# A change to a kernel

A Trainium2 kernel in raw Bass. Each change is traced through the code before it is run; then its result is given, and at the end why.

## The inputs

From the reference program:

~~~python
kernel_name = 'mk_flamingo_gated_d4_seqx_r4_d1a5c8'
~~~

The reference program's inputs, by name, type and shape:

~~~text
x: float32 [2, 1024, 256]
ctx_1024: float32 [2, 64, 256]
fside_BxS2_0: float32 [2, 64]
mask_BxSxS2_ik1: int32 [2, 1024, 64]
g_xattn: float32 [4]
g_ffn: float32 [4]
L0_xattn_Wq: float32 [256, 256]
L0_xattn_Wk: float32 [256, 256]
L0_xattn_Wv: float32 [256, 256]
L0_xattn_Wo: float32 [256, 256]
L0_ffn_Wg: float32 [8, 256]
L0_ffn_W1: float32 [8, 256, 1024]
L0_ffn_b1: float32 [8, 1024]
L0_ffn_W2: float32 [8, 1024, 256]
L0_ffn_b2: float32 [8, 256]
L1_xattn_Wq: float32 [256, 256]
L1_xattn_Wk: float32 [256, 256]
L1_xattn_Wv: float32 [256, 256]
L1_xattn_Wo: float32 [256, 256]
L1_ffn_ln1_w: float32 [256]
L1_ffn_ln2_w: float32 [256]
L1_ffn_Wq: float32 [256, 256]
L1_ffn_bq: float32 [256]
L1_ffn_Wk: float32 [256, 64]
L1_ffn_bk: float32 [64]
L1_ffn_Wv: float32 [256, 64]
L1_ffn_bv: float32 [64]
L1_ffn_qn_w: float32 [16]
L1_ffn_kn_w: float32 [16]
L1_ffn_Wg: float32 [16, 16]
L1_ffn_bg: float32 [16]
L1_ffn_Wo: float32 [256, 256]
L1_ffn_bo: float32 [256]
L1_ffn_Wr: float32 [256, 8]
L1_ffn_br: float32 [8]
L1_ffn_W1: float32 [8, 256, 1024]
L1_ffn_b1: float32 [8, 1024]
L1_ffn_W2: float32 [8, 512, 256]
L1_ffn_b2: float32 [8, 256]
L2_xattn_Wq: float32 [256, 256]
L2_xattn_bq: float32 [256]
L2_xattn_Wk: float32 [256, 256]
L2_xattn_bk: float32 [256]
L2_xattn_Wv: float32 [256, 256]
L2_xattn_bv: float32 [256]
L2_ffn_weight_q: int8 [256, 256]
L2_ffn_weight_scale: float32 [256]
L2_ffn_bias: float32 [256]
L3_xattn_ln_media_w: float32 [256]
L3_xattn_ln_media_b: float32 [256]
L3_xattn_ln_lat_w: float32 [256]
L3_xattn_ln_lat_b: float32 [256]
L3_xattn_Wq: float32 [256, 512]
L3_xattn_Wk: float32 [256, 512]
L3_xattn_Wv: float32 [256, 512]
L3_xattn_Wout: float32 [512, 256]
L3_ffn_gate_w: float32 [16, 256]
L3_ffn_w1: float32 [16, 128, 256]
L3_ffn_w2: float32 [16, 256, 128]
L3_ffn_sfc1: float32 [512, 256]
L3_ffn_sfc2: float32 [512, 256]
L3_ffn_sfc3: float32 [256, 512]
~~~

## The kernel

This version passes the check below. Parts that the changes do not touch are left out, as marked.

~~~python
from contextlib import ExitStack
import numpy as np
import concourse.bass as bass
from concourse import mybir
ALU = mybir.AluOpType
ACT = mybir.ActivationFunctionType
AX = mybir.AxisListType
F32 = mybir.dt.float32
F32R = mybir.dt.float32r
BF16 = mybir.dt.bfloat16
I32 = mybir.dt.int32
U32 = mybir.dt.uint32
I8 = mybir.dt.int8
NT = 16
# ... lines 15 to 35 left out
class Engine:
    def __init__(self, sem):
        self.sem, self.n, self.queue, self.seen = sem, 0, [], {}
    def wait(self, *marks):
        for m in marks:
            if m is None:
                continue
            if isinstance(m, list):
                self.wait(*m)
                continue
            sem, v = m
            if self.seen.get(sem.name, 0) < v:
                self.seen[sem.name] = v
                self.queue.append(lambda e, sem=sem, v=v: e.wait_ge(sem, v))
    def op(self, fn, *marks):
        self.wait(*marks)
        self.n += 1
        self.queue.append(lambda e: fn(e).then_inc(self.sem, 1))
        return (self.sem, self.n)
    def step(self, fn, *marks):
        self.wait(*marks)
        self.queue.append(fn)
    def dma(self, lot, fn, *marks):
        self.wait(*marks)
        lot.n += 16
        self.queue.append(lambda e: fn(e).then_inc(lot.sem, 16))
# ... lines 62 to 70 left out
def bc(ap, axis, n):
    v = ap.unsqueeze(axis)
    shape = list(v.shape)
    shape[axis] = n
    return v.broadcast_to(shape)
def build(nc, d, out):
    with ExitStack() as ctx:
# ... lines 78 to 80 left out
        psum = ctx.enter_context(nc.psum_tensor("psum", [128, 8, 512], F32))
# ... lines 82 to 87 left out
        PE, ACTE, DVE, POOL, SP = (Engine(sem(n)) for n in ("pe", "act", "dve", "pool", "sp"))
# ... lines 89 to 93 left out
        def rview(off, *dims):
            return view(off, *dims, mem=rounded)
        def view(off, *dims, mem=arena):
            n = int(np.prod(dims))
            v = mem[:, off:off + n]
            if len(dims) == 1:
                return v
            names = "abcdef"[:len(dims)]
            return v.rearrange(f"p ({' '.join(names)}) -> p {' '.join(names)}",
                               **{k: s for k, s in zip(names, dims)})
        X = view(0, NT, 256)
        XN = view(4096, NT, 256)
        oXT, oAW, oW, oR, oC = 8192, 12288, 16384, 32768, 49152
        XT = view(oXT, 2, 2048)
# ... lines 108 to 126 left out
        ident, ones = cst("ident"), cst("ones")
        bank_free = [None] * 8
        def mm(o, l, r, start, stop):
            return lambda e: e.matmul(o, l, r, start=start, stop=stop, skip_group_check=True)
        def group(items, *marks):
            PE.wait(*marks)
            for f in items[:-1]:
                PE.step(f)
            return PE.op(items[-1])
# ... lines 136 to 150 left out
        for buf, rows in ((xb0, RXA), (xb1, NB1 * 128), (xb3, NB3 * 128)):
# ... lines 152 to 163 left out
        DVE.wait(t_c)
        ACTE.wait(t_c)
        PE.wait(t_c)
        POOL.wait(t_c)
# ... lines 168 to 170 left out
        DVE.wait(t_tg, t_onb, t_idb)
        PE.wait(t_onb)
# ... lines 173 to 177 left out
        def layernorm(src, dst, marks, n=1, lag=1, eps=1e-5):
# ... lines 179 to 204 left out
        def to_xt(src, marks, banks=(6, 7), cols=None, war=None, dst=XT, then=None):
            done = []
            for i in range(NT // 2):
                b = banks[i % len(banks)]
                pt = psum[:, b, :].rearrange("p (t k q) -> p t k q", t=2, k=2)
                fs = []
# ... lines 211 to 218 left out
                else:
                    for k in range(2):
                        m2 = ACTE.op(lambda e, ov=ov, pt=pt, k=k: e.activation(
                            ov[:, :, k, :], pt[:, :, k, :], ACT.Identity, bias=cols[1][:, k:k + 1],
                            scale=cols[0][:, k:k + 1]), m, war)
# ... lines 224 to 253 left out
        SMX = view(oR + 7520, 8)
        SSM = view(oR + 7528, 8)
        SRC_ = view(oR + 7536, 8)
        RC = view(oR + 7544, 2, 16)
        def xattn(L, entry):
# ... lines 259 to 263 left out
            fs = [mm(kp[:, 128 * o:128 * o + 128], Wt[:, 1, k, 128 * o:128 * o + 128], ctxT[:, k, :], k == 0, k == 1)
# ... lines 265 to 281 left out
            fs = [mm(vp[64 * h:64 * h + 64, b, :], ctxT[:, k, 64 * b:64 * b + 64], Wt[:, 2, k, :], k == 0, k == 1)
# ... lines 283 to 287 left out
            for h in range(2):
                for b in range(2):
                    ov = VP[64 * h:64 * h + 64, b, :, 16 * h:16 * h + 16]
                    iv = vp[64 * h:64 * h + 64, b, :].rearrange("p (q h c) -> p q h c", h=2, c=16)[:, :, h, :]
                    if L == 2:
                        bv = sml("bvb")[64 * h:64 * h + 64, :].rearrange("p (q h c) -> p q h c", h=2, c=16)[:, :, h, :]
                        t_v = DVE.op(lambda e, ov=ov, iv=iv, bv=bv: e.tensor_tensor(ov, iv, bv, ALU.add), m, mo)
                    else:
                        t_v = DVE.op(lambda e, ov=ov, iv=iv: e.tensor_copy(ov, iv), m, mo)
            b_[1] = t_v
            tN = normed(1 if L == 0 else 0)
            tT = to_xt(xn, tN)
            t_q = []
            for c in range(4):
                for o in range(2):
# ... lines 303 to 305 left out
                    if L == 2:
                        m = ACTE.op(lambda e, b=b, o=o, c=c: e.activation(
                            qT[:, o, 512 * c:512 * c + 512], psum[:, b, :], ACT.Identity,
                            bias=sml("bqc")[:, o:o + 1]), m, entry)
# ... lines 310 to 314 left out
            ON = view(oXT, 2, 256)
            OT = view(oXT + 512, 2, 2, 128)
            marks = {}
            def normalise(t, bank, m):
                pv = psum[:, bank, 0:272].rearrange("p (q n) -> p q n", q=8)
                rc = RC[:, t % 2, :].rearrange("p (q h) -> p q h", h=2)
                m1 = DVE.op(lambda e: e.reciprocal(rc, pv[:, :, 32:34]), m)
# ... lines 322 to 343 left out
            if L == 0:
# ... lines 345 to 347 left out
                def weigh(b, q):
# ... lines 349 to 353 left out
                    m1 = DVE.op(lambda e: e.tensor_reduce(SMX[:, q:q + 1], psum[:, bk:bk + 2, :], AX.XY, ALU.max,
                                                          negate=True), m)
                    b_[bk] = b_[bk + 1] = t_e[b, q] = ACTE.op(lambda e: e.activation(
                        ET[:, q, :].rearrange("p (a n) -> p a n", a=2), psum[:, bk:bk + 2, :], ACT.Exp,
                        bias=SMX[:, q:q + 1], accum_out=SSM[:, q:q + 1]), m1, entry, l_z.all() if b else None)
                def scale_v(b):
                    _, SSM, SRC = SMS[b]
# ... lines 361 to 383 left out
            EV = view(oR + 12288, 2, 8, 128)
# ... lines 385 to 392 left out
            tE, tEV, tn, to, tm, ts = {}, {}, {}, {}, {}, {}
# ... lines 394 to 397 left out
            def mask_top(t):
# ... lines 399 to 401 left out
                m1 = DVE.op(lambda e: e.tensor_tensor(
# ... lines 403 to 413 left out
            def turn(t):
                ms = []
                for h in range(2):
# ... lines 417 to 420 left out
                    dst = EV[:, t % 2, 4 * h:4 * h + 4, :]
# ... lines 422 to 430 left out
            def value(t):
# ... lines 432 to 452 left out
        def top(Lg, E, K, o, mark):
            LV = Lg
            OH = view(o, E, K * NT)
            EQ = view(o + 512, NT, E)
            ms = []
            M_ = view(o + 1536, 2, NT)
# ... lines 459 to 461 left out
            for k in range(K):
                m1 = DVE.op(lambda e, k=k: e.tensor_reduce(M_[:, k, :], LV, AX.X, ALU.max), m)
# ... lines 464 to 473 left out
        def ranks(OH, E, KT, o, bank, mark):
# ... lines 475 to 479 left out
            R = psum[:, bank, 0:n]
            m = group([mm(R, cst("tri"), ohf, True, False), mm(R, ones, SC, False, True)], m, bank_free[bank])
            return R.rearrange("p (e k) -> p e k", e=E), SC.rearrange("p (e k) -> p e k", e=E), m
        def blocks(SC, E, KT, NB, o, bank, mark):
# ... lines 484 to 492 left out
            m1 = DVE.op(lambda e: e.tensor_tensor(V1, INC, V0, ALU.subtract), m)
# ... lines 494 to 500 left out
        def pick(R, OH, add, E, KT, o, dst, mark, sum_only=False):
# ... lines 502 to 508 left out
        def scatter(buf, src, idx, k, lot_, marks, bound=None):
# ... lines 510 to 522 left out
        def ffn0(entry):
# ... lines 524 to 528 left out
            tT = to_xt(xn, tN, then=then)
# ... lines 530 to 541 left out
            POS, EO, IDF = view(o + 1376, 32), view(o + 1408, 32), view(o + 16200, 2, 32)
            m1 = pick(R, OH, None, 8, 32, o, POS, mr)
# ... lines 544 to 568 left out
            POOL.wait(t_is, l_z.all())
# ... lines 570 to 620 left out
            def up(e_, tx):
                ms = []
                for f in range(8):
# ... lines 624 to 629 left out
                    m2 = ACTE.op(lambda e, f=f, bk=bk, hf=hf: e.activation(
                        hf.rearrange("p (c n) -> p c n", c=2), psum[:, bk:bk + 2, 0:270], ACT.Gelu,
                        bias=sml("b1c")[:, 8 * e_ + f:8 * e_ + f + 1]), m, t_w2.get(e_ - 1), ty.get(("h", f % 2)), m7)
# ... lines 633 to 678 left out
            G = view(o + 1600, 8, 256)
            lg = [lot("lgg") for _ in range(8)]
            tr = {}
            POOL.wait(*[l.all() for l in l_y], t_ig, t_w2[7], ty["b2", 7])
# ... lines 683 to 700 left out
        def ffn1(entry):
# ... lines 702 to 704 left out
            WQ, WO1, WG = view(oA, 2, 384), view(oA + 768, 4, 256), view(oA + 1792, 128)
# ... lines 706 to 723 left out
            QT = view(oW, 16384).bitcast(BF16).rearrange("p (h n) -> p h n", h=16)
            KT = view(o + 12288, 4096).bitcast(BF16).rearrange("p (h n) -> p h n", h=4)
# ... lines 726 to 742 left out
            tT = to_xt(xn, tN)
# ... lines 744 to 748 left out
            def mul_rope(t):
# ... lines 750 to 756 left out
                cs = cst("cos").rearrange("p (t c) -> p t c", c=8)[:, t % 8, :]
                sn = cst("sin").rearrange("p (t c) -> p t c", c=8)[:, t % 8, :]
                w = st.get(("ro", t - 2))
                st["t1", t] = POOL.op(lambda e: e.tensor_tensor(T1[:, s, :].rearrange("p (h c) -> p h c", c=8), x8,
                                                                bc(cs, 1, 40), ALU.mult), m, w)
# ... lines 762 to 843 left out
            OES = [view(o + 4096, 512), view(oA, 512)]
            units = [(b, j, qc, kt) for b in range(2) for j in range(4) for qc in range(2) for kt in range(4 * qc + 4)]
# ... lines 846 to 848 left out
            def score(u):
                b, j, qc, kt = units[u]
# ... lines 851 to 871 left out
            def value(u):
                b, j, qc, kt = units[u]
# ... lines 874 to 881 left out
                if end:
                    m = DVE.op(lambda e: e.tensor_copy(OES[c % 2], psum[:, ob, :]), pv_done[u], proj, mk_.get(("g", c - 2)))
                    later.setdefault(u + 4, []).append(lambda: spread(c, m))
            def spread(c, m):
                ob, OE = 6 + c % 2, OES[c % 2]
                b, j, qc = c // 8, c // 2 % 4, c % 2
                gv = GOT[j // 2][:, j % 2, 1024 * b + 512 * qc:1024 * b + 512 * qc + 512]
                m = group([mm(psum[:, ob, :], cst("sel"), OE, True, True)], m)
                m = DVE.op(lambda e: e.reciprocal(gv, psum[:, ob, :]), m, proj)
                m = mk_["n", c] = DVE.op(lambda e: e.tensor_tensor(gv, OE, gv, ALU.mult), m)
                later.setdefault(now[0] + 3, []).append(lambda: gating(c, m, gv))
            def gating(c, m, gv):
                ob, OE = 6 + c % 2, OES[c % 2]
                m = group([mm(psum[:, ob, :], WG, gv, True, True)], m, t_wq)
                m = bank_free[ob] = ACTE.op(lambda e: e.activation(OE, psum[:, ob, :], ACT.Exp, bias=NBG, scale=-1.0),
                                            m, t_nbg)
                m = DVE.op(lambda e: e.tensor_scalar(OE, OE, 1e30, 1.0, ALU.min, ALU.add), m)
                m = DVE.op(lambda e: e.reciprocal(OE, OE), m)
                m = mk_["g", c] = DVE.op(lambda e: e.tensor_tensor(gv, gv, OE, ALU.mult), m)
                for t in range(8 * (c // 8) + 4 * (c % 2), 8 * (c // 8) + 4 * (c % 2) + 4):
                    t_o[t] = m
            PE.wait(proj)
            for u in range(len(units) + 8):
                now[0] = u
                if u < len(units):
# ... lines 907 to 909 left out
                if 2 <= u <= len(units) + 1:
                    value(u - 2)
            assert not later and len(mk_) == 32
            t_sc = pe_exp[len(units) - 1]
# ... lines 914 to 921 left out
            for g in range(4):
                for t in range(4 * g, 4 * g + 4):
                    bk = 2 + t % 4
                    t_wo = group([mm(psum[:, bk, 0:256], GOT[j // 2][:, j % 2, 128 * t:128 * t + 128], WO1[:, j, :],
# ... lines 926 to 929 left out
                    m = sq_mark[t] = ACTE.op(lambda e, t=t: e.activation(
                        view(o + 12288 + 256 * (t % 2), 256), xn(t), ACT.Square, accum_out=MS[:, t:t + 1]), tb_[t],
# ... lines 932 to 941 left out
            m = DVE.op(lambda e: e.tensor_tensor(BR_, BF_, BH[:, 0, :], ALU.subtract), m)
            m = DVE.op(lambda e: e.tensor_copy(BH[:, 1, :], BR_), m)
            m = DVE.op(lambda e: e.tensor_tensor(BR_, BR_, BH[:, 1, :], ALU.subtract), m)
# ... lines 945 to 948 left out
            PL, then = logits(XT, WR.rearrange("p k e -> p (k e)"), 8, 0, lm, t_wr)
            tT = to_xt(lambda t: H2[:, t, :], tH, then=then)
# ... lines 951 to 959 left out
            m = DVE.op(lambda e: e.tensor_tensor(Lg, PL, bc(sml("brb"), 1, NT), ALU.add), t_lg, tH[15])
# ... lines 961 to 968 left out
            POOL.wait(t_sl, l_z.all())
# ... lines 970 to 974 left out
            W1 = view(oW, 8, 2, 1024)
# ... lines 976 to 981 left out
            def turn(j):
                m = group([lambda e, k=k: e.transpose(psum[:, 0, 128 * k:128 * k + 128],
                                                      XG[:, j % 2, 128 * k:128 * k + 128], ident) for k in range(2)],
                          tg[j], bank_free[0])
                tt[j] = m
                for k in range(2):
                    m2 = ACTE.op(lambda e, k=k: e.activation(XGT[:, j % 2, k, :], psum[:, 0, 128 * k:128 * k + 128],
                                                             ACT.Copy, scale=sml("ln2c")[:, k:k + 1]), m, tu.get(j - 2),
# ... lines 990 to 992 left out
            def up(j):
                bk = 1 + 2 * (j % 2)
                PE.wait(t_er, t_br, tx[j], bank_free[bk], bank_free[bk + 1])
                def first(e):
                    regs[j] = e.value_load(ER[0:1, j:j + 1], min_val=0, max_val=7)
                PE.step(first)
                for c in range(2):
                    fs = [lambda e, c=c: e.matmul(
# ... lines 1001 to 1003 left out
                    for k in range(2):
                        fs.append(lambda e, c=c, k=k: e.matmul(
# ... lines 1006 to 1008 left out
                    tu[j] = group(fs, t_wu[-1])
# ... lines 1010 to 1017 left out
            def lift(j):
                m = group([lambda e, f=f: e.transpose(psum[:, 5, 128 * f:128 * f + 128],
                                                      AC[:, j % 2, 128 * f:128 * f + 128], ident) for f in range(4)],
# ... lines 1021 to 1024 left out
            def down(j):
                bk = 6 + j % 2
                fs = [lambda e: e.matmul(psum[:, bk, 0:256], onb[0:3, :],
                                         B2R[:, bass.ds(regs[j], 1), :].rearrange("p e n -> p (e n)"),
                                         start=True, stop=False, skip_group_check=True)]
                for f in range(4):
                    fs.append(lambda e, f=f: e.matmul(
# ... lines 1032 to 1034 left out
                tyo[j] = group(fs, tat[j], t_w2, bank_free[bk])
                m = ACTE.op(lambda e: e.activation(Y[:, j % 2, :], psum[:, bk, 0:256], ACT.Copy), tyo[j], ty.get(j - 2),
# ... lines 1037 to 1054 left out
            G = view(o, 8, 256)
            lg = [lot("lgg") for _ in range(8)]
            tr = {}
            POOL.wait(*[l.all() for l in l_y], tu[NB1 - 1])
            mg = {}
            def fetch(t):
                mg[t] = gather(yb1, SLI, t, G[:, t % 8, :], lg[t % 8], tr.get(t - 8))
            def combine(t):
                s = t % 8
                m = DVE.op(lambda e: e.tensor_tensor(G[:, s, :], G[:, s, :], xn(t), ALU.add), mg[t], tb_[t])
                tr[t] = DVE.op(lambda e: e.scalar_tensor_tensor(
                    out=xs(t), in0=G[:, s, :], scalar=gate, in1=xs(t), op0=ALU.mult, op1=ALU.add), m)
# ... lines 1067 to 1072 left out
        def ffn2(entry):
# ... lines 1074 to 1079 left out
            AMX, XSC, INV = view(o + 512, NT), view(o + 528, NT), view(o + 544, NT)
            Q1, QH = view(o + 1024, 2, 4, 256), view(o + 3072, 1024).bitcast(BF16).rearrange("p (s n) -> p s n", s=2)
            QTT = view(o + 4096, 4, 128).bitcast(BF16).rearrange("p s (k n) -> p s k n", k=2)
            V = view(o + 4608, 4, 256)
            MAG = 12582912.0
            tN = normed(1)
            st = {}
            def quantise(g):
                c, s = slice(4 * g, 4 * g + 4), g % 2
                q1 = Q1[:, s].rearrange("p t n -> p (t n)")
                m = DVE.op(lambda e: e.tensor_reduce(AMX[:, c], XN[:, c, :], AX.X, ALU.max, apply_absolute_value=True),
# ... lines 1091 to 1093 left out
                for i in range(4):
                    t = 4 * g + i
                    m1 = DVE.op(lambda e, t=t, i=i: e.tensor_scalar(Q1[:, s, i, :], xn(t), INV[:, t:t + 1], MAG, ALU.mult,
                                                                    ALU.add), m, st.get(("q", g - 2)))
                m = DVE.op(lambda e: e.tensor_scalar(q1, q1, MAG, -128.0, ALU.subtract, ALU.max), m1)
                st["q", g] = DVE.op(lambda e: e.tensor_scalar(QH[:, s, :], q1, 127.0, None, ALU.min),
                                    m, st.get(("t", 4 * g - 5)))
            def turn(t):
                g, i, s = t // 4, t % 4, t % 2
                pb = psum[:, s, 0:128].bitcast(BF16)
                m = group([lambda e, k=k: e.transpose(pb[:, 128 * k:128 * k + 128],
                                                      QH[:, g % 2, 256 * i + 128 * k:256 * i + 128 * k + 128], idb)
                           for k in range(2)], st["q", g], bank_free[s])
                st["t", t] = m
                bank_free[s] = st["e", t] = ACTE.op(lambda e: e.activation(
                    QTT[:, t % 4, :, :].rearrange("p k n -> p (k n)"), pb, ACT.Copy), m, st.get(("m", t - 4)), entry)
            def product(t):
                po = psum[:, 2 + t % 4, 0:256]
                m = group([mm(po, QTT[:, t % 4, k, :], WB[:, k, :], k == 0, k == 1) for k in range(2)],
                          st["e", t], t_wb, bank_free[2 + t % 4])
                st["m", t] = m
                bank_free[2 + t % 4] = m = DVE.op(lambda e: e.scalar_tensor_tensor(
                    out=V[:, t % 4, :], in0=po, scalar=XSC[:, t:t + 1], in1=sml("wsb"), op0=ALU.mult, op1=ALU.mult),
                    m, st.get(("x", t - 4)))
                st["b", t] = POOL.op(lambda e: e.tensor_tensor(V[:, t % 4, :], V[:, t % 4, :], sml("q8b"), ALU.add), m)
            def add(t):
                st["x", t] = DVE.op(lambda e: e.scalar_tensor_tensor(
                    out=xs(t), in0=V[:, t % 4, :], scalar=gate, in1=xs(t), op0=ALU.mult, op1=ALU.add), st["b", t])
                put_x(t, st["x", t])
            quantise(0)
            for i in range(NT + 4):
                if i % 4 == 0 and i + 4 < NT:
                    quantise(i // 4 + 1)
                for f, lag in ((turn, 0), (product, 2), (add, 4)):
                    if 0 <= i - lag < NT:
                        f(i - lag)
        def xattn3(entry):
            gate = TG[:, 3:4]
# ... lines 1132 to 1146 stand in the diff
            l_cx = lot("lcx")
            m = SP.dma(l_cx, lambda e: e.dma_start(CN, d["ctx"]), entry)
            m = DVE.op(lambda e: e.bn_stats(ST[:, 0, :], CN), m, tN[15])
            m = DVE.op(lambda e: e.bn_aggr(MV[:, 0, :], ST[:, 0, :]), m)
            m = rstd(0, 1, 1.0, 1e-5, m, MV[:, :, 1], RS)
            m = DVE.op(lambda e: e.tensor_scalar(CN, CN, MV[:, 0, 0:1], RS[:, 0:1], ALU.subtract, ALU.mult), m)
            m_c = group([lambda e, k=k: e.transpose(psum[:, 0, 128 * k:128 * k + 128], CN[:, 128 * k:128 * k + 128], ident)
                       for k in range(2)], m, bank_free[0])
            tN = layernorm_all(xn, xn, tN)
            tT = to_xt(xn, tN, cols=(sml("lwc"), sml("lbc")))
            for k in range(2):
                t_ct = ACTE.op(lambda e, k=k: e.activation(CT[:, k, :], psum[:, 0, 128 * k:128 * k + 128], ACT.Identity,
                                                           bias=sml("mbc")[:, k:k + 1], scale=sml("mwc")[:, k:k + 1]),
                               m_c, entry, tT[15])
            bank_free[0] = t_ct
            marks = {}
            ring = [0]
            side = [0]
            def evac(dst, src, *ms):
                side[0] += 1
# ... lines 1167 to 1239 stand in the diff
                    sv = psum[:, bk:bk + 2, :].rearrange("p a n -> p (a n)")
                    nm = NM[:, g, h:h + 1]
                    m2 = ACTE.op(lambda e: e.activation(P[:, u % 3, 0:1024], sv, ACT.Exp, bias=nm,
                                                        scale=0.125, accum_out=SM[:, g, h:h + 1]),
# ... lines 1244 to 1253 stand in the diff
                        bk = 4 + turns[0] % 2
                        turns[0] += 1
                        rows = 128 if g < 2 else 64
                        m = group([lambda e, i=i, bk=bk, i0=i0, rows=rows: e.transpose(
# ... lines 1258 to 1266 stand in the diff
                            m2 = DVE.op(lambda e, dst=dst, src=src: e.tensor_copy(dst, src), w)
                        bank_free[bk] = m2
                        ms.append(m2)
                    marks["tr", u] = m
                def value(n, i0, i1):
                    h, qc = n % 8, n // 8
                    fs = []
# ... lines 1274 to 1301 stand in the diff
                              marks["on", t], bank_free[7])
                    marks["t2", t] = m
                    bank_free[7] = marks["ott", t] = ACTE.op(lambda e: e.activation(
                        OTT.rearrange("p k n -> p (k n)"), psum[:, 7, :], ACT.Copy), m, marks.get("wo"))
                def out_3(t):
                    m = group([mm(psum[:, 7, 0:256], OTT[:, k, :], WO3[:, k, :], k == 0, k == 3) for k in range(4)],
                              marks["ott", t], bank_free[7])
                    marks["wo"] = m
                    g = 8 * b + t
# ... lines 1311 to 1327 stand in the diff
                        top_of(u - 1)
                    for place in range(3):
                        for p in now:
                            if p[0] == place:
                                p[1](*p[2:])
                        if 2 <= u < 66 and place < 2:
                            turn(u - 2, ((0, 1), (2,))[place])
                        if place == 0 and 1 <= u < 65:
                            weigh(u - 1)
                        if place == 1 and u < 64:
                            score(u)
                        if u >= 65:
                            for f in steps[:2]:
                                f()
                            steps = steps[2:]
                marks = {"pv_all": marks["pv_all"], "wo": marks["wo"], ("t1", -1): marks["t1", 7],
                         ("t2", -1): marks["t2", 7], ("t2", -2): marks["t2", 6]}
            load_w3b(marks["pv_all"])
        def ffn3(entry):
            gate = TG[:, 7:8]
            o = oR
            w1 = view(oW + 4096, 16, 2, 128)
            w2 = view(oW + 8192, 16, 256)
            F1, F2 = view(oW + 12288, 2, 512), view(oW + 13312, 2, 512)
            F3 = view(oW + 14336, 4, 256)
            tN = normed(0)
            lm = [None]
            PL, then = logits(XT, sml("wg3"), 16, 0, lm)
            tT = to_xt(xn, tN, then=then)
            m = lm[0]
            HS = view(o, 4, 2048)
# ... lines 1359 to 1363 left out
            GW = view(oT + 378, 16)
            W12 = view(w + 3456, 2, NT)
            m1 = DVE.op(lambda e: e.tensor_tensor(GW, M_[:, 1, :], M_[:, 0, :], ALU.subtract), m)
            m1 = ACTE.op(lambda e: e.activation(GW, GW, ACT.Exp), m1)
            R, SC, mr = ranks(OH, 16, 32, w, 1, m)
            m2 = DVE.op(lambda e: e.tensor_scalar(W12[:, 0, :], GW, 1.0, None, ALU.add), m1)
# ... lines 1370 to 1378 left out
            POOL.wait(t_sl, l_z.all())
# ... lines 1380 to 1383 left out
            def shared(c):
                for f in range(4):
                    n = 4 * c + f
                    b1, b2 = 2 * (n % 2) + 2, 2 * (n % 2) + 3
                    m1 = group([mm(psum[:, b1, :], F1[:, k, 128 * f:128 * f + 128], XT[:, k, 512 * c:512 * c + 512],
                                   k == 0, k == 1) for k in range(2)], l_w4.all(), tT[4 * c], tT[4 * c + 3],
                               bank_free[b1])
                    m2 = group([mm(psum[:, b2, :], F2[:, k, 128 * f:128 * f + 128], XT[:, k, 512 * c:512 * c + 512],
# ... lines 1392 to 1394 left out
                    m = ACTE.op(lambda e, sv=sv, b1=b1: e.activation(sv, psum[:, b1, :], ACT.Sigmoid), m1,
# ... lines 1396 to 1400 left out
                for t in range(4 * c, 4 * c + 4):
                    bk = 6 + t % 2
                    m1 = group([mm(psum[:, bk, 0:256], HS[:, f, 128 * t:128 * t + 128], F3[:, f, :], f == 0, f == 3)
                                for f in range(4)], m, bank_free[bk])
                    tX[t] = bank_free[bk] = DVE.op(lambda e, t=t, bk=bk: e.scalar_tensor_tensor(
                        out=xs(t), in0=psum[:, bk, 0:256], scalar=gate, in1=xs(t), op0=ALU.mult, op1=ALU.add), m1)
# ... lines 1407 to 1417 left out
            def turn(j):
                bk = j % 2
                m = group([lambda e, k=k: e.transpose(psum[:, bk, 128 * k:128 * k + 128],
                                                      XG[:, j % 4, 128 * k:128 * k + 128], ident) for k in range(2)],
                          tg[j], bank_free[bk])
                tt[j] = m
                bank_free[bk] = tx[j] = ACTE.op(lambda e: e.activation(
                    XGT[:, j % 3, :, :].rearrange("p k n -> p (k n)"), psum[:, bk, 0:256], ACT.Copy),
                    m, tu.get(j - 3), entry)
            def up(j):
                bk = 2 + j % 2
                PE.wait(t_er, tx[j], bank_free[bk], t_w3b)
                def first(e):
                    regs[j] = e.value_load(ER[0:1, j:j + 1], min_val=0, max_val=15)
                PE.step(first)
# ... lines 1433 to 1440 left out
            def down(j):
                bk = 4 + j % 2
                m = group([lambda e: e.transpose(psum[:, bk, 0:128], H[:, j % 2, :], ident)], th[j], bank_free[bk])
# ... lines 1444 to 1447 left out
            def last(j):
# ... lines 1449 to 1453 left out
                bank_free[bk] = m = ACTE.op(lambda e: e.activation(Y[:, j % 3, :], psum[:, bk, 0:256], ACT.Copy),
# ... lines 1455 to 1471 left out
            G = view(oW + 4096, 8, 256)
            lg = [lot("lgg") for _ in range(8)]
            tr, mg = {}, {}
            POOL.wait(*[l.all() for l in l_y], t_w, tu[NB3 - 1])
            def fetch(t):
                for k in range(2):
                    s = (2 * t + k) % 8
                    mg[t, k] = gather(yb3, SLI, NT * k + t, G[:, s, :], lg[s], tr.get(2 * t + k - 8))
            def combine(t):
                for k in range(2):
                    s = (2 * t + k) % 8
                    tX[t] = tr[2 * t + k] = DVE.op(lambda e, k=k, s=s: e.scalar_tensor_tensor(
                        out=xs(t), in0=G[:, s, :], scalar=W12[:, k, t:t + 1], in1=xs(t), op0=ALU.mult, op1=ALU.add),
# ... lines 1485 to 1494 left out
        t_w3a, t_w3b = [], []
        t_wu = []
        def load_w1u(marks):
            for c in range(4):
                m = SP.dma(l_wu, lambda e, c=c: e.dma_start(view(oW + 4096 * c, 4096), d["w1u"][:, 4096 * c:4096 * c + 4096]),
                           marks[c])
            t_wu.append(m)
        def load_w3(mark):
            t_w3a.append(SP.dma(l_w3, lambda e: e.dma_start(view(oW, 4096), d["w3a"]), mark))
        def load_w3b(mark):
            n = 3072
            SP.dma(l_w4, lambda e: e.dma_start(view(oW + 12288, n), d["w3b"][:, 8192:8192 + n]), mark)
            t_w3b.append(SP.dma(l_w5, lambda e: e.dma_start(view(oW + 4096, 8192), d["w3b"][:, 0:8192])))
# ... lines 1508 to 1527 left out
        SP.wait(l_o.all())
        blk = ctx.enter_context(nc.Block())
        @blk.tensor
        def _(e):
            PE.play(e)
# ... lines 1533 to 1544 left out
def constants():
# ... lines 1546 to 1550 left out
    put("ident", np.eye(128))
# ... lines 1552 to 1568 left out
def lay_out(i):
    f = lambda n: np.asarray(i[n])
    tok = lambda a: np.ascontiguousarray(a.reshape(16, 128, -1).transpose(1, 0, 2))
    rows = lambda a, k: np.ascontiguousarray(a.reshape(k, 128, -1).transpose(1, 0, 2))
# ... lines 1573 to 1650 left out
~~~

## The check

Each version is built for the chip and then run in the instruction-level simulator with its race detector on. The run must end, and the outputs must be finite and agree with the reference within bounds. A version can fail by a data race, a semaphore race, a deadlock, NaN or inf, wrong values, a read of memory that it has not written, or a refusal by the build. The simulator fills memory that was never written with NaN and refuses most reads of bytes that still belong to an earlier tile. The race detector takes semaphore waits and drains, with what follows from them, as order. Queue order serves between TensorE's matmuls and transposes, except in the row-tile case below; on another engine it does not order a compute instruction's write after an earlier compute instruction's read, whatever the distance. It also counts as data races, when nothing orders them, two engines on one PSUM bank and 32-partition quadrant, reads included; two matmuls from different row tiles of one tiling mode into one bank and quadrant; and two Pool instructions in which different Q7 cores both read or both write the same 16 partitions, the cores being counted from each operand's start partition. A wait on an engine's compute instruction covers its earlier compute instructions. Most reads of SBUF or PSUM bytes last written under another tensor's name are refused, padding included.

## Change 1, to the kernel above

~~~diff
--- before.py
+++ after.py
@@ -1132,15 +1132,16 @@
             o = oR
             WQ, WK, WV = view(oW, 2, 512), view(oW + 1024, 2, 512), view(oW + 2048, 2, 512)
             WO3 = view(oW + 3072, 4, 256)
-            QT, KT = view(o, 4, 1024), view(o + 4096, 4, 1088)
-            V = view(o + 8448, 9, 512)
-            P = view(o + 13056, 3, 1088)
-            CN = view(o + 13056, 256)
-            PTT = [[view(oW + 4096 + 2048 * (2 * i + g), 4, 512) for g in range(2)] + [view(4096 + 2048 + 512 * i, 1, 512)]
-                   for i in range(3)]
-            CS, CT = view(4096, 4, 512), view(4096 + 3584, 2, 128)
-            OE, ON, OTT = view(oAW, 4, 512), view(oAW + 2048, 2, 512), view(oAW + 3072, 4, 128)
-            MXC, NM, SM, SC_ = (view(oAW + 3584 + 128 * i, NT, 8) for i in range(4))
+            KS, QS = rview(o, 8, 1088), rview(oW + 12288, 2, 8, 256)
+            V, VC = view(o + 8704, 8, 512), view(4096 + 3072, 512)
+            P = view(o + 12800, 3, 1088)
+            CN = view(o + 12800, 256)
+            PTT = [[view(oW + 4096 + 1024 * (2 * i + g), 4, 256) for g in range(2)] + [view(4096 + 2048 + 256 * i, 1, 256)]
+                   for i in range(4)]
+            CS, CT = view(4096, 4, 256), view(4096 + 3584, 2, 128)
+            OE, ON, OTT = view(oAW, 4, 256), view(oAW + 2048, 2, 512), view(oAW + 3072, 4, 128)
+            MXC = view(oAW + 3584, 128)
+            NM, SM, SC_ = (view(oAW + 3584 + 128 * i, NT, 8) for i in range(1, 4))
             N8 = view(oT + 200, 1)
             t_n8 = POOL.op(lambda e: e.memset(N8, -0.125), entry)
             tN = normed(0)
@@ -1167,73 +1168,105 @@
                 if side[0] % 2:
                     return ACTE.op(lambda e: e.activation(dst, src, ACT.Copy), *ms)
                 return DVE.op(lambda e: e.tensor_copy(dst, src), *ms)
-            t_q, t_k, t_v = [], [], []
+            t_k, t_v = [], []
             def project(fs, dst, n_rows, n, lst, *ms):
                 bk = ring[0] % 4
                 ring[0] += 1
                 m = group([f(psum[0:n_rows, bk, 0:n]) for f in fs], *ms, bank_free[bk])
                 bank_free[bk] = evac(dst, psum[0:n_rows, bk, 0:n], m, entry)
                 lst.append(bank_free[bk])
-            def project_qk(b):
+            def halves(bk, n, p, dst, twice):
+                ms = []
+                for a in range(2):
+                    h, src = 2 * p + a, psum[64 * a:64 * a + 64, bk, 0:n]
+                    m = ACTE.op(lambda e, h=h, a=a, src=src: e.activation(dst(0, a, h), src, ACT.Copy), *twice)
+                    ms.append(m)
+                    ms.append(DVE.op(lambda e, h=h, a=a, src=src: e.scalar_tensor_tensor(
+                        out=dst(1, 1 - a, h), in0=src, scalar=1.0, in1=dst(0, a, h), op0=ALU.mult, op1=ALU.subtract),
+                        m, *twice))
+                return ms
+            def project_k(b):
                 tm = [tT[8 * b + i] for i in range(8)]
-                for w, dst, lst in ((WQ, QT, t_q), (WK, KT, t_k)):
-                    for c in range(2):
-                        for h in range(4):
-                            yield lambda w=w, dst=dst, lst=lst, c=c, h=h: project([lambda p, k=k: mm(
-                                p, w[:, k, 128 * h:128 * h + 128],
-                                XT[:, k, 1024 * b + 512 * c:1024 * b + 512 * c + 512], k == 0, k == 1) for k in range(2)],
-                                dst[:, h, 512 * c:512 * c + 512], 128, 512, lst, t_w3a, tm)
-                for h in range(4):
-                    yield lambda h=h: project([lambda p, k=k: mm(
-                        p, WK[:, k, 128 * h:128 * h + 128], CT[:, k, 64 * b:64 * b + 64], k == 0, k == 1)
-                        for k in range(2)], KT[:, h, 1024:1088], 128, 64, t_k, t_ct)
+                for c in range(3):
+                    src, n = (XT[:, :, 1024 * b + 512 * c:1024 * b + 512 * c + 512], 512) if c < 2 else \
+                        (CT[:, :, 64 * b:64 * b + 64], 64)
+                    for p in range(4):
+                        def step(c=c, p=p, src=src, n=n):
+                            bk = ring[0] % 4
+                            ring[0] += 1
+                            m = group([mm(psum[:, bk, 0:n], WK[:, k, 128 * p:128 * p + 128], src[:, k, :], k == 0, k == 1)
+                                       for k in range(2)], t_w3a, tm, t_ct, bank_free[bk])
+                            bank_free[bk] = halves(bk, n, p, lambda part, half, h: KS[
+                                64 * half:64 * half + 64, h, 512 * c:512 * c + n], [m, entry])
+                            t_k.append(bank_free[bk])
+                        yield step
+            def project_q(b, G, bk):
+                c, p = divmod(G, 4)
+                m = group([mm(psum[:, bk, 0:256], WQ[:, k, 128 * p:128 * p + 128],
+                              XT[:, k, 1024 * b + 256 * c:1024 * b + 256 * c + 256], k == 0, k == 1) for k in range(2)],
+                          t_w3a, [tT[8 * b + 2 * c + i] for i in range(2)], bank_free[bk])
+                ms = []
+                for a in range(2):
+                    h, src = 2 * p + a, psum[64 * a:64 * a + 64, bk, 0:256]
+                    hs = [QS[64 * i:64 * i + 64, 0, h, :] for i in range(2)]
+                    ls = [QS[64 * i:64 * i + 64, 1, h, :] for i in range(2)]
+                    for i in (a, 1 - a):
+                        m1 = ACTE.op(lambda e, i=i, hs=hs, src=src: e.activation(hs[i], src, ACT.Copy), m, entry, tT[15])
+                        ms.append(m1)
+                    for i in (a, 1 - a):
+                        ms.append(DVE.op(lambda e, i=i, a=a, hs=hs, ls=ls, src=src: e.scalar_tensor_tensor(
+                            out=ls[i], in0=src, scalar=1.0, in1=hs[a], op0=ALU.mult, op1=ALU.subtract), m1, entry, tT[15]))
+                bank_free[bk] = marks["q", G] = ms
             def project_v(b):
                 for i in range(8):
                     project([lambda p, k=k, i=i: mm(p, XT[:, k, 1024 * b + 128 * i:1024 * b + 128 * i + 128], WV[:, k, :],
                                                     k == 0, k == 1) for k in range(2)], V[:, i, :], 128, 512, t_v)
                 project([lambda p, k=k: mm(p, CT[:, k, 64 * b:64 * b + 64], WV[:, k, :], k == 0, k == 1)
-                         for k in range(2)], V[0:64, 8, :], 64, 512, t_v)
-            steps = list(project_qk(0))
+                         for k in range(2)], VC[0:64, :], 64, 512, t_v)
+            def first_q(b):
+                return [lambda G=G, bk=bk: project_q(b, G, bk) for G, bk in ((0, 4), (1, 5), (2, 7))]
+            steps = list(project_k(0))
             for b in range(2):
                 prev = marks.get("pv_all")
                 for f in steps:
                     f()
+                for f in first_q(b):
+                    f()
                 project_v(b)
-                steps = list(project_qk(1)) if b == 0 else []
-                units = [(4 * qc + t, h) for qc in range(2) for h in range(8) for t in range(4)]
+                steps = list(project_k(1)) if b == 0 else []
+                units = [(2 * c + t, h) for c in range(4) for h in range(8) for t in range(2)]
                 turns = [0]
-                PE.wait(t_q, t_k, t_v)
+                PE.wait(t_k, t_v)
                 ACTE.wait(prev, tT[15], t_ct)
                 DVE.wait(prev, tT[15], t_ct, t_n8)
-                def context(t, bk=7):
-                    g = 8 * b + t
-                    m = None
-                    for a in range(2):
-                        m = group([mm(psum[:, bk, 64 * h:64 * h + 64], QT[64 * a:64 * a + 64, h // 2, 128 * t:128 * t + 128],
-                                      KT[64 * a:64 * a + 64, h // 2, 1024:1088], True, True) for h in range(a, 8, 2)],
-                                  bank_free[bk], m)
+                def context(G, bk=7):
+                    fs = []
+                    for j in range(4):
+                        t, h = units[4 * G + j]
+                        fs += [mm(psum[:, bk, 64 * j:64 * j + 64], QS[:, i, h, 128 * (t % 2):128 * (t % 2) + 128],
+                                  KS[:, h, 1024:1088], i == 0, i == 1) for i in range(2)]
+                    m = group(fs, marks["q", G], bank_free[bk])
+                    c0 = 64 * b + 4 * G
                     m1 = DVE.op(lambda e: e.tensor_reduce(
-                        MXC[:, g, :], psum[:, bk, :].rearrange("p (h l) -> p h l", h=8), AX.X, ALU.max), m)
-                    bank_free[bk] = marks["cs", t] = ACTE.op(
-                        lambda e: e.activation(CS[:, t % 4, :], psum[:, bk, :], ACT.Copy),
-                        m, m1, marks.get(("e", 4 * 7 + t - 4)) if t >= 4 else None)
+                        MXC[:, c0:c0 + 4], psum[:, bk, 0:256].rearrange("p (h l) -> p h l", h=4), AX.X, ALU.max), m)
+                    bank_free[bk] = marks["cs", G] = ACTE.op(
+                        lambda e: e.activation(CS[:, G % 4, :], psum[:, bk, 0:256], ACT.Copy),
+                        m, m1, marks.get(("e", 4 * G - 13)))
                 def score(u):
                     t, h = units[u]
-                    g = 8 * b + t
                     bk = 2 * (u % 2)
-                    r0 = 64 * (h % 2)
-                    m = group([mm(psum[:, bk + c, :], QT[r0:r0 + 64, h // 2, 128 * t:128 * t + 128],
-                                  KT[r0:r0 + 64, h // 2, 512 * c:512 * c + 512], True, True) for c in range(2)],
-                              bank_free[bk], bank_free[bk + 1])
+                    m = group([mm(psum[:, bk + c, :], QS[:, i, h, 128 * (t % 2):128 * (t % 2) + 128],
+                                  KS[:, h, 512 * c:512 * c + 512], i == 0, i == 1) for i in range(2) for c in range(2)],
+                              marks["q", u // 4], bank_free[bk], bank_free[bk + 1])
                     marks["s", u] = m
                 def top_of(u):
                     t, h = units[u]
-                    g, bk = 8 * b + t, 2 * (u % 2)
+                    g, bk, u0 = 8 * b + t, 2 * (u % 2), 64 * b + u
                     sv = psum[:, bk:bk + 2, :].rearrange("p a n -> p (a n)")
                     nm = NM[:, g, h:h + 1]
                     m1 = DVE.op(lambda e: e.tensor_reduce(nm, sv, AX.X, ALU.max), marks["s", u])
                     marks["nm", u] = DVE.op(lambda e: e.scalar_tensor_tensor(
-                        out=nm, in0=nm, scalar=MXC[:, g, h:h + 1], in1=N8, op0=ALU.max, op1=ALU.mult), m1, marks["cs", t])
+                        out=nm, in0=nm, scalar=MXC[:, u0:u0 + 1], in1=N8, op0=ALU.max, op1=ALU.mult), m1, marks["cs", u // 4])
                 def weigh(u):
                     t, h = units[u]
                     g, bk = 8 * b + t, 2 * (u % 2)
@@ -1244,10 +1277,10 @@
                                  marks["nm", u], marks.get(("tr", u - 3)))
                     bank_free[bk] = bank_free[bk + 1] = m2
                     marks["e", u] = ACTE.op(lambda e: e.activation(
-                        P[:, u % 3, 1024:1088], CS[:, t % 4, 64 * h:64 * h + 64], ACT.Exp, bias=nm, scale=0.125,
-                        accum_out=SC_[:, g, h:h + 1]), marks["cs", t])
+                        P[:, u % 3, 1024:1088], CS[:, u // 4 % 4, 64 * (u % 4):64 * (u % 4) + 64], ACT.Exp, bias=nm, scale=0.125,
+                        accum_out=SC_[:, g, h:h + 1]), marks["cs", u // 4])
                 def turn(u, gs):
-                    n, t4 = u // 4, u % 4
+                    n, t2 = divmod(u, 2)
                     ms = marks.setdefault(("pt", n), [])
                     for g in gs:
                         i0, i1 = ((0, 4), (4, 8), (8, 9))[g]
@@ -1258,9 +1291,9 @@
                             psum[0:rows, bk, 128 * (i - i0):128 * (i - i0) + 128],
                             P[:, u % 3, 128 * i:128 * i + rows], ident) for i in range(i0, i1)],
                             marks["e", u], bank_free[bk])
-                        dst = PTT[n % 3][g][0:rows, :, 128 * t4:128 * t4 + 128]
+                        dst = PTT[n % 4][g][0:rows, :, 128 * t2:128 * t2 + 128]
                         src = psum[0:rows, bk, 0:128 * (i1 - i0)].rearrange("p (i n) -> p i n", n=128)
-                        w = [m, marks.get(("pv", n - 3))]
+                        w = [m, marks.get(("pv", n - 4))]
                         if g == 0:
                             m2 = ACTE.op(lambda e, dst=dst, src=src: e.activation(dst, src, ACT.Copy), w)
                         else:
@@ -1274,28 +1307,29 @@
                     for i in range(i0, i1):
                         k = 128 if i < 8 else 64
                         for a in range(2):
-                            fs.append(mm(psum[64 * a:64 * a + 64, 6, :], V[0:k, i, 64 * (h + a):64 * (h + a) + 64],
-                                         PTT[(n + a) % 3][i // 4][0:k, i % 4, :], i == 0, i == 8))
+                            fs.append(mm(psum[64 * a:64 * a + 64, 6, 0:256],
+                                         (V[:, i] if i < 8 else VC[0:64])[:, 64 * (h + a):64 * (h + a) + 64],
+                                         PTT[(n + a) % 4][i // 4][0:k, i % 4, :], i == 0, i == 8))
                     m = group(fs, marks["pt", n], marks["pt", n + 1], bank_free[6] if i0 == 0 else None)
                     if i1 == 9:
                         marks["pv", n] = marks["pv", n + 1] = marks["pv_all"] = m
-                        bank_free[6] = marks["oe", n] = DVE.op(lambda e: e.tensor_copy(OE[:, h // 2, :], psum[:, 6, :]),
-                                                               m, marks.get(("t1", 4 * qc - 1)))
+                        bank_free[6] = marks["oe", n] = DVE.op(lambda e: e.tensor_copy(OE[:, h // 2, :], psum[:, 6, 0:256]),
+                                                               m, marks.get(("t1", 2 * qc - 1)))
                         if h == 6:
-                            g = slice(8 * b + 4 * qc, 8 * b + 4 * qc + 4)
+                            g = slice(8 * b + 2 * qc, 8 * b + 2 * qc + 2)
                             m1 = DVE.op(lambda e: e.tensor_tensor(SM[:, g, :], SM[:, g, :], SC_[:, g, :], ALU.add),
-                                        marks["e", 32 * qc + 31])
+                                        marks["e", 16 * qc + 15])
                             marks["ri", qc] = DVE.op(lambda e: e.reciprocal(SM[:, g, :], SM[:, g, :]), m1)
                 def out_1(t):
                     si = SM[:, 8 * b + t, :]
                     m = group([lambda e, k=k: e.transpose(psum[:, 7, 128 * k:128 * k + 128],
-                                                          OE[:, k, 128 * (t % 4):128 * (t % 4) + 128], ident)
-                               for k in range(4)], [marks["oe", 8 * (t // 4) + h] for h in (0, 2, 4, 6)], bank_free[7])
+                                                          OE[:, k, 128 * (t % 2):128 * (t % 2) + 128], ident)
+                               for k in range(4)], [marks["oe", 8 * (t // 2) + h] for h in (0, 2, 4, 6)], bank_free[7])
                     marks["t1", t] = m
                     bank_free[7] = marks["on", t] = DVE.op(lambda e: e.tensor_tensor(
                         ON[:, t % 2, :].rearrange("p (h c) -> p h c", h=8),
                         psum[:, 7, :].rearrange("p (h c) -> p h c", h=8),
-                        bc(si, 2, 64), ALU.mult), m, marks["ri", t // 4], marks.get(("t2", t - 2)))
+                        bc(si, 2, 64), ALU.mult), m, marks["ri", t // 2], marks.get(("t2", t - 2)))
                 def out_2(t):
                     m = group([lambda e, k=k: e.transpose(psum[:, 7, 128 * k:128 * k + 128],
                                                           ON[:, t % 2, 128 * k:128 * k + 128], ident) for k in range(4)],
@@ -1311,17 +1345,20 @@
                     bank_free[7] = tX[g] = DVE.op(lambda e: e.scalar_tensor_tensor(
                         out=xs(g), in0=psum[:, 7, 0:256], scalar=gate, in1=xs(g), op0=ALU.mult, op1=ALU.add), m)
                 plan = {}
-                for n in range(0, 16, 2):
+                for n in range(0, 32, 2):
                     for j, (i0, i1) in enumerate(((0, 2), (2, 4), (4, 6), (6, 9))):
-                        plan.setdefault(4 * n + 10 + j, []).append((1, value, n, i0, i1))
-                for qc in range(2):
-                    for t in range(4):
-                        i = 32 * qc + 24 + 15 + t
+                        plan.setdefault(2 * n + 6 + j, []).append((1, value, n, i0, i1))
+                for qc in range(4):
+                    for t in range(2):
+                        i = 16 * qc + 23 + t
                         for j, f in enumerate((out_1, out_2, out_3)):
-                            plan.setdefault(i + j, []).append(((0, 2, 1)[j], f, 4 * qc + t))
-                for t in range(4):
-                    context(t, 4 + t)
-                    plan.setdefault(30 + t, []).append((2, context, 4 + t))
+                            plan.setdefault(i + j, []).append(((0, 2, 1)[j], f, 2 * qc + t))
+                for G in range(16):
+                    if G >= 3:
+                        plan.setdefault(4 * G - 11, []).append((2, project_q, b, G, 7))
+                    if G >= 1:
+                        plan.setdefault(4 * G - 4, []).append((2, context, G))
+                context(0)
                 for u in range(max(plan) + 1):
                     now = plan.get(u, [])
                     if 1 <= u < 65:
~~~

### Trace

1. Hunks, in order.
 - Layout: `KS` and `QS` (F32R `rview`) replace `QT`/`KT`. `V`, `VC`, `P`, `CN`, four `PTT` sets of 256 columns, `CS`, `OE` and `MXC` move.
 - Projections: `halves`, `project_k`, `project_q`, `VC`, `first_q` (banks 4, 5, 7).
 - `context` runs per group G of four units; `score` becomes two K=128 passes; `top_of` and `weigh` are reindexed.
 - `turn` uses `n % 4`; `value` and `out_1` work on 256-token chunks.
 - `plan` has new step numbers and adds `project_q` on bank 7.

2. Layout arithmetic.
 - At `o`: `KS` 8·1088 = 8704, so 0..8704; `V` 8704..12800; `P` 12800 + 3264 = 16064, below 16384 (`oC - oR`).
 - At `oW`: weights 0..4096; `PTT` 4096 + 1024·8 = 12288; `QS` 12288..16384. These are disjoint.
 - In the XN area: `CS` 4096..5120, third `PTT` pieces 6144..7168, `VC` 7168..7680, `CT` 7680..7936.
 - At `oAW`: `OE` 0..1024, `ON` 2048..3072, `OTT` 3072..3584, `MXC` to 3712, the other three to 4096. No overlap anywhere.

3. Is the split product right? For h = 2p+a, `halves` writes the rounded K into rows 64a and `src*1.0 - hi` into rows 64(1-a). `QS[:, 0, h]` holds q's high part in both halves, and `QS[:, 1, h]` the low part in both. Two K=128 matmuls give qhi·(khi+klo) + qlo·(khi+klo). This is the full dot product, to the precision of two rounded parts.

4. Operand legality. `scalar_tensor_tensor` has in0 in PSUM and in1 in SBUF, both starting at partition 64a. That is one PSUM input, as the Trainium skill's PSUM page allows, and one SBUF input, so the two-SBUF-input quadrant hazard does not arise. The output starts in the other half, at partition 0 or 64, in SBUF. Both score operands are F32R and written as F32R by ScalarE or VectorE under `rounded`, the name they are read by. The definition of `rounded` is left out, but `rview` belongs to the passing code.

5. Do ScalarE and VectorE meet on a bank quadrant? In `halves`, ACT a=0 reads rows 0–63, and DVE a=0 waits for that `m`. ACT a=1 may run beside DVE a=0, on rows 64–127, and the skill's PSUM page says different quadrants of one bank run clean. DVE a=1 waits for ACT a=1. In `project_q`, both ACT copies for a precede `m1`, and both DVE ops wait for `m1`; ACT for a=1 is again in the other quadrants. All marks go into `bank_free[bk] = marks["q", G] = ms`, and `Engine.wait` unrolls lists, including the nested lists in `t_k`.

6. Overwriting `QS`. `project_q(G)` runs at step 4G-11 and replaces the heads of G-4, whose units are 4G-16..4G-13.
 - G=4: step 5, with scores 0..3 at steps 0..3 and `context(0)` earlier.
 - G=9: step 25, with its old units 20..23 scored by step 23.
 - G=15: step 49, with units 44..47 scored by step 47.
 The ACT writes wait for `m`, a PE group behind those scores, and a wait on it covers them. DVE's read of the old `hs` is in `marks["q", G-4]`, which PE waited for before the scores. First needs: `score(4G)` at step 4G and `context(G)` at 4G-4, both after 4G-11; groups 0..2 come from `first_q`.

7. `context` and `CS`. Units 4G+j give h = 2(G%4)+j//2 and t%2 = j%2, matching `QS` heads 2p and 2p+1 and the 256-token chunk G//4. Each column block finishes i=0 and i=1 before the next `start`, so a later bit-clear costs no open accumulation. `CS[:, G % 4]` was read by units 4G-16..4G-13, and the wait `("e", 4G - 13)` names the last; `weigh(4G-13)` is at step 4G-12, so the mark exists. For G<4 of b=1 the key is absent; `ACTE.wait(prev, ...)` waits for the last value group, which depends on every transpose and so on every `e`. `MXC` index 64b+u agrees with c0 = 64b+4G, and `marks["cs", u // 4]` covers the reduce because the ACT copy waits for `m1`.

8. Is `VC` written over live `xn`? Its bytes lie in XN, and `project_v(0)` precedes `ACTE.wait(prev, tT[15], t_ct)`. The evacuation waits for its PE group `m`, which follows all `to_xt` transposes on PE, so their reads are covered. The producers of `xn` come before through those transposes. Closed by `evac(dst, ..., m, entry)`.

9. `PTT` and `value`. `value(n)` starts at step 2n+6 and needs units 2n..2n+3; `turn(2n+3)` is at step 2n+5. Overwriting needs `("pv", n-4)`: for even n the value ends at 2n+1 and the first `turn(2n)` is at 2n+2; an odd n has an earlier mark. n=4: pv 0 ends at step 9, turn(8) at step 10. At b=1 `prev` orders both writers. `P` keeps `("tr", u - 3)`.

10. `OE` and the tail. The last `value` of n=8qc is at 16qc+9, and `out_1(2qc-1)` is at 16qc+8, so `("t1", 2qc-1)` exists. The last pair of chunk qc ends at 16qc+21; `out_1` starts at 16qc+23. `marks["e", 16qc+15]` is set at 16qc+16. `out_2(t+1)` at place 2 follows `out_3(t)` at place 1 of the same step, so "wo" protects `OTT`. The last plan step is 48+24+2 = 74; steps 65..74 offer 20 slots for 12 `project_k(1)` steps.

11. `KS` for b=1. Its writes begin at step 65; the last score is at 63 and the last context at 56. `halves` waits for `m`, behind them on PE. Banks 0..3 carry `weigh` marks, the last set at step 64.

12. Bank 7 is shared by `project_q`, `context` and the three `out_` steps. Each PE group waits for `bank_free[7]`, and each evacuation renews it; the `context` copy waits for its reduce. `first_q` takes banks 4 and 5 through `bank_free`, and `turn` waits for the resulting lists.

13. Could a deadlock arise? Each wait names a mark already made when its queue entry is added, so the waits follow one build order and no cycle forms. `load_w3b(marks["pv_all"])` overwrites `QS` only after the last value group, behind all scores, which waited for all `QS` writers and DVE readers.

14. Earlier use of `QS`'s bytes: some of those lines are left out, yet each write waits for `m`, `entry` and `tT[15]`, and the old version also put `PTT` there.

15. Weighing: no fault is found on the printed lines. The riskiest access is the single-buffered `QS` refill, closed by the ACT waits on `m` and the score's wait on `marks["q", u // 4]`. What remains is the unseen `rounded` and the two-part precision. The forecast is a pass.

Verdict before the run: it passes the check (chance of passing: 84 in 100).

### Result

The version passed the check.

## Why change 1 passed

A near version produced NaN or inf:

~~~text
NonfiniteError: dt.float32@arena_set+4288:[[53200, 128], [1, 64]]_acted has 1 nonfinite elements, 0.01220703125%
~~~

From that version to this one:

~~~diff
--- before.py
+++ after.py
@@ -1262,10 +1262,10 @@
                 def top_of(u):
                     t, h = units[u]
-                    g, bk = 8 * b + t, 2 * (u % 2)
+                    g, bk, u0 = 8 * b + t, 2 * (u % 2), 64 * b + u
                     sv = psum[:, bk:bk + 2, :].rearrange("p a n -> p (a n)")
                     nm = NM[:, g, h:h + 1]
                     m1 = DVE.op(lambda e: e.tensor_reduce(nm, sv, AX.X, ALU.max), marks["s", u])
                     marks["nm", u] = DVE.op(lambda e: e.scalar_tensor_tensor(
-                        out=nm, in0=nm, scalar=MXC[:, 64 * b + u:64 * b + u + 1], in1=N8, op0=ALU.max, op1=ALU.mult), m1, marks["cs", u // 4])
+                        out=nm, in0=nm, scalar=MXC[:, u0:u0 + 1], in1=N8, op0=ALU.max, op1=ALU.mult), m1, marks["cs", u // 4])
                 def weigh(u):
                     t, h = units[u]
~~~

The place that could most easily have broken is the moment at which `b` is evaluated. `Engine.op` only queues `lambda e: ...`, and the queue is played after the build, when the loop `for b in range(2)` has left `b` at 1. `top_of` sets `u0 = 64 * b + u` in its own call, so the queued lambda reads `MXC[:, u0:u0 + 1]` with the right half. `context` does the same with `c0`, and the earlier kernel did it with `g`.

In the near version the slice `64 * b + u` stood inside the lambda. For the first half it then read column 64+u, which `context` fills only in the second half, so the bias could miss the context maximum.

The message fits: 4288 - 4096 = 192 = 64·3, the block of `CS` for units 3, 19, 35 or 51. One element is bad out of 128·64 = 8192 (0.0122%). Likely a first-half unit, whose context score lay far above the maximum used, overflowed the `ACT.Exp`. The stale column was likely finite. The deciding rule, Python's late binding in a queued lambda, follows from the code; the message shows the symptom.

On a chip. No chip run of this version is shown, and a pass in the simulator leaves that open.

The trace in hindsight. The forecast was right, but no step closed the real risk. Step 7's "`MXC` index 64b+u agrees with c0" is true of the value and does not ask when `b` is read.

Step 2, "No overlap anywhere", is false: `CN` and `P` both start at `o + 12800`, sharing 256 columns. `CN` is last read by the transposes in `m_c`, which precede the scores on PE, and `P` is written after those scores.

Step 10, "steps 65..74 offer 20 slots", is false: `steps[:2]` runs inside `for place in range(3)`, so 10·3·2 = 60 slots for 12 steps.

The pass settles for the simulator step 15's doubts, the unseen `rounded` and the precision. Steps 4 and 14 rested partly on left-out lines. Step 4's "The output starts in the other half" holds in `halves` but not throughout `project_q`, which also writes `ls[a]`, in the same half as `src`. Step 1's "move" is loose as well: `CS`, `OE` and `MXC` keep their start offsets and change only in shape.

To carry over. When an edit puts a new index into an operand built inside a queued lambda, check for each name in it whether it is a parameter, a default or a local of that call, or an outer loop variable that will hold its last value when the queue is played.
